# A change to a kernel

A Trainium2 kernel in raw Bass. Each change is traced through the code before it is run; then its result is given, and at the end why.

## The inputs

From the reference program:

~~~python
kernel_name = 'mk_cond_seq_d2_seqx_r2_2882f8'
~~~

The reference program's inputs, by name, type and shape:

~~~text
x: float32 [2, 2048, 512]
cond_1024: float32 [2, 512]
L0_cond_w_scale: float32 [512, 512]
L0_cond_w_offset: float32 [512, 512]
L0_cond_wq: float32 [512, 512]
L0_cond_wk: float32 [512, 512]
L0_cond_wv: float32 [512, 512]
L0_cond_wo: float32 [512, 512]
L0_cond_mlp_ln_scale: float32 [512]
L0_cond_w1: float32 [512, 2048]
L0_cond_w2: float32 [2048, 512]
L1_cond_attention_weights: float32 [512, 16]
L1_cond_temperature: float32 [1, 1, 16]
L1_cond_values: float32 [512, 16, 64]
L1_cond_operator: float32 [1024, 512]
L1_cond_ff1: float32 [1024, 512]
L1_cond_ff1_bias: float32 [1, 1, 512]
L1_cond_ff2: float32 [512, 512]
L1_cond_ff2_bias: float32 [1, 1, 512]
L1_cond_ln_gamma: float32 [512]
L1_cond_ln_beta: float32 [512]
~~~

## The kernel

This version passes the check below. Parts that the changes do not touch are left out, as marked.

~~~python
from contextlib import ExitStack
import concourse.bass as bass
import numpy as np
from concourse import mybir
F32 = mybir.dt.float32
F32R = mybir.dt.float32r
ACT = mybir.ActivationFunctionType
ALU = mybir.AluOpType
AX = mybir.AxisListType
P = 128
B, L, D = 2, 2048, 512
DC = D // P
NH, KD = 16, 32
G = P // KD
NG = NH // G
MLP = 2048
MC = MLP // P
TB = 512
NB = L // TB
TT = TB // P
LT = L // P
H2, K2 = 16, 64
HK = H2 * K2
HC = HK // P
S3 = 3 * KD
HD = KD // 2
QK = 2 * NG
EPS1 = 1e-5
# ... lines 29 to 37 stand in the diff
AHEAD = JOBS + 3
NA = B * NB
STACK = 16 * 2 * 3
def clear(nc, sems):
    sems = list(sems)
    with nc.Block() as block:
        @block.sync
        def _(sp):
            for s in sems[0::4]:
                sp.sem_clear(s)
        @block.scalar
        def _(act):
            for s in sems[1::4]:
                act.sem_clear(s)
        @block.vector
        def _(dve):
            for s in sems[2::4]:
                dve.sem_clear(s)
        @block.gpsimd
        def _(pool):
            for s in sems[3::4]:
                pool.sem_clear(s)
def phase(nc, ctx, names):
    return {n: ctx.enter_context(nc.semaphore(n)) for n in names.split()}
def prepare(nc, c, a):
    with ExitStack() as ctx:
        def sb(name, shape, dt=F32):
            return ctx.enter_context(nc.sbuf_tensor(name, shape, dt))
        wh, wl = sb("qkv_hi", [P, DC, 3 * D], F32R), sb("qkv_lo", [P, DC, 3 * D], F32R)
        tab = sb("rotary", [P, 2, L])
        wa, wb = sb("pre_wa", [P, DC, D]), sb("pre_wb", [P, DC, D])
        cond, b1 = sb("cond", [P, DC, B]), sb("b1_in", [P, DC])
        x, xn = sb("x_in_sb", [P, 2, TT, D]), sb("x_norm", [P, 2, TT, D])
        st, mv = sb("x_stats", [P, 2, TT, 6]), sb("x_mv", [P, 2, TT, 2])
        va, sd, rs = sb("x_var", [P, 2, TT]), sb("x_sd", [P, 2, TT]), sb("x_rstd", [P, 2, TT])
        hf = sb("h_full", [P, DC, TB])
        hh, hl = sb("h_hi", [P, 2, DC, TB], F32R), sb("h_lo", [P, 2, DC, TB], F32R)
        ra, rb, rot = sb("rot_a", [P, 2, TB]), sb("rot_b", [P, 2, TB]), sb("rotated", [P, 2, TB])
        rh, rl = sb("rot_hi", [P, 4, TB], F32R), sb("rot_lo", [P, 4, TB], F32R)
        vst = sb("v_stage", [P, 2, NG, TT, P])
        wps = sb("wp_stage", [P, 2, D])
        ps = ctx.enter_context(nc.psum_tensor("ps_pre", [P, 8, 512], F32))
        raw = vst[:].rearrange("p a g j n -> p a (g j n)")
        s = phase(nc, ctx, "pre_cond_in pre_w_in pre_ident_set pre_mem_set pre_vec_done pre_vec_out pre_tab_in0 pre_tab_in1 "
                           "pre_wq_in0 pre_wq_in1 pre_w_hi pre_w_lo pre_x_in0 pre_x_in1 pre_stats pre_aggr pre_var pre_root "
                           "pre_rstd pre_xn pre_turned pre_full pre_hi pre_lo pre_mm pre_rot_ops pre_rot pre_rhi pre_rlo "
                           "pre_v_out pre_wp_out pre_ff_in pre_op_in pre_b1_out "
                           "pre_st_h0 pre_st_h1 pre_st_h2 pre_st_h3 pre_st_l0 pre_st_l1 pre_st_l2 pre_st_l3 "
                           "pre_st_v0 pre_st_v1 pre_st_wp0 pre_st_wp1")
        s = {n[4:]: v for n, v in s.items()}
        clear(nc, s.values())
        uses = []
        for n in range(NA):
            uses += [("qk", n * QK + i) for i in range(QK)] + [("v", n * TT + j) for j in range(TT)]
            if n == 1:
                uses += [("b1", 0)]
            if n in (2, 3, 5, 6):
                uses += [("wp", (n - 2 - n // 4) * 2 + i) for i in range(2)]
        at_use = {u: i for i, u in enumerate(uses)}
        x_v = a["x"].rearrange("(n j p) f -> n p j f", n=NA, p=P)
        def bank(kind, number):
            return ps[:, 2 + at_use[kind, number] % 6, :]
        def wait_done(e, kind, number):
            e.wait_ge(s["mm"], at_use[kind, number] + 1)
        with nc.Block() as block:
            @block.sync
            def _(sp):
                def load_x(n):
                    if n >= 2:
                        sp.wait_ge(s["xn"], TT * (n - 1))
                    sp.dma_start(x[:, n % 2], x_v[n]).then_inc(s[f"x_in{n % 2}"], 16)
                def load_w(f):
                    if f >= 2:
                        sp.wait_ge(s["w_lo"], 2 * (f - 1))
                    sp.dma_start(raw[:, f % 2, 0:3 * D], a["wqkv"][:, f, :]).then_inc(s[f"wq_in{f % 2}"], 16)
                def load_tab(t0, t1, sem):
                    sp.dma_start(tab[:, :, t0:t1], a["rotary"][:, :, t0:t1]).then_inc(s[sem], 16)
                load_x(0)
                sp.dma_start(cond[:], a["condT"]).then_inc(s["cond_in"], 16)
                load_w(0)
# ... lines 118 to 126 left out
                for n in range(NA):
# ... lines 128 to 139 left out
                    for i in range(QK):
                        u = n * QK + i
                        for hl_at, sem, done, src in ((0, f"st_h{u % 4}", "rhi", rh), (1, f"st_l{u % 4}", "rlo", rl)):
                            sp.wait_ge(s[done], u + 1)
                            dst = a["qk"][i % 2, b, hl_at, (i // 2) * P:(i // 2 + 1) * P, cols]
                            sp.dma_start(dst, src[:, u % 4, :].bitcast(F32)).then_inc(s[sem], 16)
# ... lines 146 to 159 left out
            def _(pe):
                def wait_bank(kind, number):
# ... lines 162 to 164 left out
                    if i >= 6:
                        before, m = uses[i - 6]
                        sem, each = {"qk": ("rot_ops", 3), "v": ("v_out", 1), "wp": ("wp_out", 1), "b1": ("b1_out", 1)}[before]
                        pe.wait_ge(s[sem], each * (m + 1))
# ... lines 169 to 177 left out
                def wait_product(n, i, first):
                    if first and i == 0:
# ... lines 180 to 182 left out
                    if first and i == 1 and n == 0:
                        pe.wait_ge(s["w_lo"], 2 * DC)
                    if first and i == 2:
                        pe.wait_ge(s["lo"], DC * (n + 1))
                def project(n, i):
# ... lines 188 to 190 left out
                    for m, (w, h) in enumerate(((wh, hh), (wl, hh), (wh, hl))):
# ... lines 192 to 196 left out
                def values(n, j):
                    number = n * TT + j
                    wait_bank("v", number)
                    for m, (w, h) in enumerate(((wh, hh), (wl, hh), (wh, hl))):
# ... lines 201 to 223 left out
                for v, w in enumerate((wa, wb)):
# ... lines 225 to 247 left out
            def _(dve):
                def stats(n):
# ... lines 250 to 258 left out
                    nc.vector.tensor_scalar(va[:, n % 2], mv[:, n % 2, :, 1], EPS1, None, ALU.add).then_inc(s["var"], 1)
# ... lines 260 to 294 left out
                nc.vector.tensor_copy(c["offset"][:], ps[:, 7, n_vec:2 * n_vec]).then_inc(s["vec_out"], 1)
# ... lines 296 to 305 left out
                for n in range(NA):
# ... lines 307 to 314 left out
                    if n == 1:
                        wait_done(dve, "b1", 0)
                        b1b = b1[:].unsqueeze(2).broadcast_to([P, DC, B])
                        nc.vector.tensor_tensor(c["bias1"][:].rearrange("p (f b) -> p f b", b=B),
                                                bank("b1", 0)[:, 0:DC * B].rearrange("p (f b) -> p f b", b=B), b1b,
                                                ALU.add).then_inc(s["b1_out"], 1)
            @block.scalar
            def _(act):
                sc_v = c["scale"][:].rearrange("p (f b) -> p f b", b=B)
                of_v = c["offset"][:].rearrange("p (f b) -> p f b", b=B)
# ... lines 325 to 345 left out
                    nc.scalar.activation(rh[:, u % 4, :], rot[:, u % 2, :], ACT.Copy).then_inc(s["rhi"], 1)
                def keep_v(n, j):
                    number = n * TT + j
                    wait_done(act, "v", number)
                    if j == 0 and n >= 2:
                        act.wait_ge(s[f"st_v{n % 2}"], 16 * (n // 2))
                    if number == 0:
                        act.wait_ge(s["w_lo"], 2 * DC)
                    nc.scalar.activation(vst[:, n % 2, :, j, :], bank("v", number).rearrange("p (g n) -> p g n", g=NG),
                                         ACT.Copy).then_inc(s["v_out"], 1)
                root(0)
                for f in range(DC):
                    act.wait_ge(s[f"wq_in{f % 2}"], 16 * (f // 2 + 1))
                    for cols, scale in ((slice(0, D), float(D) ** -0.5), (slice(D, 3 * D), 1.0)):
                        nc.scalar.activation(wh[:, f, cols], raw[:, f % 2, cols], ACT.Copy, scale=scale)\
                            .then_inc(s["w_hi"], 1)
                    if f == 1:
                        act.wait_ge(s["vec_out"], 2)
                        affine(0, 0)
                        affine(0, 1)
                affine(0, 2)
                affine(0, 3)
                root(1)
                for n in range(NA):
                    for i in range(QK):
                        if i:
                            rotated_hi(n * QK + i - 1)
                        if n + 1 < NA and 2 <= i < 2 + DC:
                            affine(n + 1, i - 2)
                        if i == 6 and n + 2 < NA:
                            root(n + 2)
                    keep_v(n, 0)
                    rotated_hi(n * QK + QK - 1)
                    for j in range(1, TT):
                        keep_v(n, j)
                    if n in (2, 3, 5, 6):
                        for i in range(2):
                            m = (n - 2 - n // 4) * 2 + i
                            wait_done(act, "wp", m)
                            if m >= 2:
                                act.wait_ge(s[f"st_wp{m % 2}"], 16 * (m // 2))
                            nc.scalar.activation(wps[:, m % 2, :], bank("wp", m), ACT.Copy).then_inc(s["wp_out"], 1)
            @block.gpsimd
            def _(pool):
                def rotated_lo(u):
                    pool.wait_ge(s["rhi"], u + 1)
                    if u >= 4:
                        pool.wait_ge(s[f"st_l{u % 4}"], 16 * (u // 4))
                    nc.gpsimd.tensor_tensor(rl[:, u % 4, :], rot[:, u % 2, :], rh[:, u % 4, :].bitcast(F32),
                                            ALU.subtract).then_inc(s["rlo"], 1)
                nc.gpsimd.memset(c["ident"][:], 0.0).then_inc(s["mem_set"], 1)
                nc.gpsimd.memset(c["ones"][:], 1.0).then_inc(s["mem_set"], 1)
                pool.wait_ge(s["mem_set"], 2)
                nc.gpsimd.affine_select(out=c["ident"][:], in_=c["ident"][:], compare_op=ALU.not_equal, fill=1.0,
                                        base=0, pattern=[[-1, P]], channel_multiplier=1).then_inc(s["ident_set"], 1)
                for u in range(NA * QK):
                    pool.wait_ge(s["rot_ops"], 3 * (u + 1))
                    if u >= 2:
                        pool.wait_ge(s["rlo"], u - 1)
                    nc.gpsimd.tensor_tensor(rot[:, u % 2, :], ra[:, u % 2, :], rb[:, u % 2, :], ALU.add)\
                        .then_inc(s["rot"], 1)
                    if u:
                        rotated_lo(u - 1)
                rotated_lo(NA * QK - 1)
def plan(halves, attend, nexts):
    if not attend:
        return [{"half": 0, "b": 0, "w": j, "n": 0, "k": j, "job": (0, j)} for j in range(AHEAD)]
    steps = []
    for half, b in enumerate(halves):
        for w in range(STEPS):
            j = w + AHEAD
            job = (b, j) if j < STEPS else (1 - b, j - STEPS) if nexts[half] else None
            steps.append({"half": half, "b": b, "w": w, "n": w // LT, "k": w % LT, "job": job})
    return steps
def attend_groups(nc, c, a, g, s, t, ps, halves=(0, 1), attend=True, nexts=(True, True)):
    steps = plan(halves, attend, nexts)
    o_ps, l_ps = ps[:, 0, :], ps[:, 1, :]
    sT = [ps[:, 2 + i, :] for i in range(3)]
    mx = [ps[:, 5 + i, :] for i in range(3)]
    blocks = len(halves) * NB if attend else 0
# ... lines 426 to 433 stand in the diff
        return s[f"max_set{e % 2}"], 16 * G * (e // 2 + 1)
    clear(nc, s.values())
    with nc.Block() as block:
        @block.sync
        def _(sp):
            mx_uses, ended, ending = 0, 0, None
            loaded = {}
            def load_q(gq, b, n):
                cols = slice(n * TB, (n + 1) * TB)
                for part, hl in enumerate((0, 1, 0)):
                    for half in range(2):
                        src = a["qk"][0, b, hl, bass.ds(gq * P + half * 64, 64), cols].rearrange("(h i) t -> i h t", h=G)
                        at = part * KD + half * HD
                        sp.dma_start(t["qS"][at:at + HD, :, cols].bitcast(F32), src).then_inc(s[f"q_in{n}"], 16)
                loaded[f"q_in{n}"] = loaded.get(f"q_in{n}", 0) + STACK
            def load_k(gk, b):
                for part, hl in enumerate((0, 0, 1)):
                    for half in range(2):
                        src = a["qk"][1, b, hl, bass.ds(gk * P + half * 64, 64), :].rearrange("(h i) t -> i h t", h=G)
                        at = part * KD + half * HD
                        sp.dma_start(t["kS"][at:at + HD, b].bitcast(F32), src).then_inc(s["k_in"], 16)
                loaded["k_in"] = loaded.get("k_in", 0) + STACK
            def load_v(gv, b):
                sp.dma_start(t["v"][:, b].rearrange("p k n -> p (k n)"), a["v"][b, bass.ds(gv * P, P), :])\
                    .then_inc(s["v_in"], 16)
                loaded["v_in"] = loaded.get("v_in", 0) + 16
            def columns(i):
                b, n = halves[i // NB], i % NB
                return slice(b * L + n * TB, b * L + (n + 1) * TB)
            def store_values(i):
                cols = columns(i)
                sp.wait_ge(s["o_kept"], i + 1)
                sp.dma_start(a["yT"][bass.ds(g * P, P), cols], t["o"][:]).then_inc(s["y_stored"], 16)
            def store_sums(i):
                cols = columns(i)
                sp.wait_ge(s["l_kept"], i + 1)
                sp.dma_start(a["lS"][bass.ds(g * G, G), cols], t["l"][0::KD, :]).then_inc(s["l_stored"], 16)
            if not attend:
                load_q(g, 0, 0)
                load_k(g, 0)
                load_q(g, 0, 1)
                load_v(g, 0)
                load_q(g, 0, 2)
            for at, st in enumerate(steps):
                if attend:
                    w, b, base = st["w"], st["b"], st["half"] * STEPS
                    gn = g if b == 0 else g + 1
                    if w == 0:
                        if at:
                            sp.wait_ge(s["score"], G * base)
                        load_q(g, b, NB - 1)
                    if nexts[st["half"]]:
                        if w == 2:
                            load_k(gn, 1 - b)
                        if w == 4:
                            if base:
                                sp.wait_ge(s["pv"], base)
                            load_v(gn, 1 - b)
                        if w % LT == 1 and w > LT:
                            n = w // LT - 1
                            sp.wait_ge(s["score"], G * (base + LT * (n + 1)))
                            load_q(gn, 1 - b, n)
                if ending is not None:
                    e, n = ending
                    sp.wait_ge(s["mx_free"], mx_uses + (TT + 1 if st["job"] else 1))
                    mx_uses += 1
                    for h in range(G):
                        dst = t["qS"][S3:S3 + 1, h, n * TB:(n + 1) * TB].bitcast(F32)
                        sp.dma_start(dst.rearrange("a (j p) -> a j p", p=P),
                                     t["mT"][h * TT:(h + 1) * TT, e % 2, :].bitcast(F32))\
                            .then_inc(s[f"max_set{e % 2}"], 16)
                    ending = None
                if st["job"]:
                    mx_uses += TT
                    if at in ends:
                        ending = ended, st["job"][1] // JOBS
                        ended += 1
                if attend and at >= LT and at % LT == 3:
                    store_values(at // LT - 1)
                if attend and at >= LT and at % LT == LAST_AT + 3:
                    store_sums(at // LT - 1)
            if blocks:
                store_values(blocks - 1)
                store_sums(blocks - 1)
                sp.wait_ge(s["y_stored"], 16 * blocks)
                sp.wait_ge(s["l_stored"], 16 * blocks)
            for name, count in loaded.items():
                sp.wait_ge(s[name], count)
            for e in range(max(0, ended - 2), ended):
                sem, value = max_sem(e)
                sp.wait_ge(sem, value)
        @block.tensor
        def _(pe):
            mx_uses = 0
            def score(st, at, h):
                u = at * G + h
                if u >= 3:
                    pe.wait_ge(s["exp"], u - 2)
# ... lines 532 to 535 left out
            def wait_stacks(st):
# ... lines 537 to 539 left out
                if not attend:
# ... lines 541 to 551 left out
            def maxima(st, k):
# ... lines 553 to 558 left out
                n, h, q = j // JOBS, j // TT % G, j % TT
# ... lines 560 to 569 left out
            def values(w):
                n, k = w // LT, w % LT
                half = steps[w]["half"]
                pe.wait_ge(s["exp"], G * (w + 1))
                if k == 0 and n:
                    pe.wait_ge(s["o_kept"], n)
                if half and w % STEPS == 0:
                    pe.wait_ge(s["v_in"], 16 * half)
                for h in range(G):
                    rows = slice(h * KD, (h + 1) * KD)
                    mm = nc.tensor.matmul(o_ps[rows, :], t["v"][:, steps[w]["b"], k, rows],
                                          t["p"][:, w % PR, h, :], start=(k == 0), stop=(k == LT - 1))
                mm.then_inc(s["pv"], 1)
            def sums(w):
                n, k = w // LT, w % LT
                if k == PE_SUMS[0] and n:
                    pe.wait_ge(s["l_kept"], n)
                pe.wait_ge(s["exp"], G * (w + 1))
                for h in range(G):
                    mm = nc.tensor.matmul(l_ps[h * KD:(h + 1) * KD, :], c["ones"][:, 0:KD], t["p"][:, w % PR, h, :],
                                          start=(k == PE_SUMS[0]), stop=False)
                mm.then_inc(s["psum"], 1)
            def last_sums(n):
                pe.wait_ge(s["acc_done"], POOL_ADDS * (n + 1))
                for h in range(G):
                    mm = nc.tensor.matmul(l_ps[h * KD:(h + 1) * KD, :], c["ones"][:, 0:KD], t["acc"][:, n % 2, h, :],
                                          start=False, stop=True)
                mm.then_inc(s["sum_done"], 1)
            ended, ending = 0, None
            for at, st in enumerate(steps):
                if attend and st["k"] == 0 and at:
                    sem, value = max_sem(at // LT - 1)
                    pe.wait_ge(sem, value)
                for i in range(G):
                    if attend:
# ... lines 605 to 607 left out
                if attend and at:
                    values(at - 1)
                    if (at - 1) % LT in PE_SUMS:
                        sums(at - 1)
                    if at >= LT and at % LT == LAST_AT:
                        last_sums(at // LT - 1)
                if ending is not None:
                    turn_maxima(ending)
                    ending = None
                if at in ends:
                    ending = ended
                    ended += 1
            if attend:
                values(end - 1)
                last_sums(blocks - 1)
        @block.vector
        def _(dve):
            mx_uses, ended, ending = 0, 0, None
            def maxima(st, k):
                nonlocal mx_uses
                r = st["job"][1] % JOBS
                if r == 0 and k == 0 and ended:
                    dve.wait_ge(s["neg_max"], ended)
                dve.wait_ge(s["mx_full"], mx_uses + 1)
                nc.vector.tensor_reduce(t["pm"][:, r, k:k + 1], mx[mx_uses % 3], AX.X, ALU.max)\
                    .then_inc(s["mx_free"], 1)
                mx_uses += 1
            def end_maxima(e):
                dve.wait_ge(s["mx_free"], mx_uses)
                nc.vector.tensor_reduce(t["nm"][:, e % 2, :], t["pm"][:], AX.X, ALU.max, negate=True)\
                    .then_inc(s["neg_max"], 1)
            def keep_maxima(e):
                nonlocal mx_uses
                dve.wait_ge(s["mx_full"], mx_uses + 1)
                if e >= 2:
                    sem, value = max_sem(e - 2)
                    dve.wait_ge(sem, value)
                nc.vector.tensor_copy(t["mT"][:, e % 2, :], mx[mx_uses % 3][0:JOBS, 0:P]).then_inc(s["mx_free"], 1)
                mx_uses += 1
            for at, st in enumerate(steps):
                for i in range(TT if st["job"] else 0):
                    maxima(st, i)
                if ending is not None:
                    keep_maxima(ending)
                    ending = None
                if at in ends:
                    end_maxima(ended)
                    ending = ended
                    ended += 1
        @block.scalar
        def _(act):
            def exps(at, heads):
                for h in heads:
                    if at >= PR:
                        v = at - PR
                        if v % LT not in PE_SUMS:
                            act.wait_ge(s["acc_done"], added(v, h))
                        elif h == 0:
                            act.wait_ge(s["psum"], summed(v))
                        if h == 0:
                            act.wait_ge(s["pv"], v + 1)
                    act.wait_ge(s["score"], at * G + h + 1)
                    nc.scalar.activation(t["p"][:, at % PR, h, :], sT[(at * G + h) % 3], ACT.Exp)\
                        .then_inc(s["exp"], 1)
            def keep_values(n):
                act.wait_ge(s["pv"], LT * (n + 1))
                if n:
                    act.wait_ge(s["y_stored"], 16 * n)
                nc.scalar.activation(t["o"][:], o_ps, ACT.Copy).then_inc(s["o_kept"], 1)
            def keep_sums(n):
                act.wait_ge(s["sum_done"], n + 1)
                if n:
                    act.wait_ge(s["l_stored"], 16 * n)
                nc.scalar.activation(t["l"][:], l_ps, ACT.Copy).then_inc(s["l_kept"], 1)
            for at, st in enumerate(steps if attend else []):
                if at >= LT and at % LT == 1:
                    keep_values(at // LT - 1)
                if at >= LT and at % LT == LAST_AT + 1:
                    keep_sums(at // LT - 1)
                exps(at, range(G))
            if attend:
                keep_values(blocks - 1)
                keep_sums(blocks - 1)
        @block.gpsimd
        def _(pool):
# ... lines 693 to 711 stand in the diff
            return ctx.enter_context(nc.sbuf_tensor(name, shape, dt))
        t = dict(
            kS=sb("k_stack", [S3 + 1, B, G, L], F32R), qS=sb("q_stack", [S3 + 1, G, L], F32R),
            v=sb("v_tok", [P, B, LT, P]), p=sb("probs", [P, PR, G, TB]), acc=sb("prob_sums", [P, 2, G, TB]),
            pm=sb("part_max", [P, JOBS, L // TB]), nm=sb("neg_max_sb", [P, 2, JOBS]),
# ... lines 717 to 723 stand in the diff
        with nc.Fori(0, NG - 1) as g:
            attend_groups(nc, c, a, g, s, t, ps)
        attend_groups(nc, c, a, NG - 1, s, t, ps, nexts=(True, False))
def split_weights(nc, ctx, name, jobs, width):
    s = phase(nc, ctx, " ".join(f"{name}_{n}" for n in ("sw_in0", "sw_in1", "sw_hi", "sw_lo")))
    s = {n[len(name) + 1:]: v for n, v in s.items()}
    raw = ctx.enter_context(nc.sbuf_tensor(f"{name}_raw", [P, 2, width], F32))
    clear(nc, s.values())
    with nc.Block() as block:
        @block.sync
        def _(sp):
            for i, (src, _, _) in enumerate(jobs):
                if i >= 2:
                    sp.wait_ge(s["sw_lo"], i - 1)
                sp.dma_start(raw[:, i % 2, 0:src.shape[1]], src).then_inc(s[f"sw_in{i % 2}"], 16)
        @block.scalar
        def _(act):
            for i, (src, hi, _) in enumerate(jobs):
                act.wait_ge(s[f"sw_in{i % 2}"], 16 * (i // 2 + 1))
                nc.scalar.activation(hi, raw[:, i % 2, 0:src.shape[1]], ACT.Copy).then_inc(s["sw_hi"], 1)
        @block.vector
        def _(dve):
            for i, (src, hi, lo) in enumerate(jobs):
                dve.wait_ge(s["sw_hi"], i + 1)
                nc.vector.tensor_tensor(lo, raw[:, i % 2, 0:src.shape[1]], hi.bitcast(F32), ALU.subtract)\
                    .then_inc(s["sw_lo"], 1)
def prepare_out(nc, ctx, a, wh, wl, room):
    s = phase(nc, ctx, "wo_in0 wo_in1 wo_hi wo_lo wo_l_in wo_rl wo_rl_stored")
    lt, raw = room[:, 0, 0:2, :], room[:, 1, 0:2, :]
    l_v, r_v = (a[n].rearrange("h (c t) -> (h c) t", t=TB) for n in ("lS", "rl"))
    clear(nc, s.values())
    with nc.Block() as block:
        @block.sync
        def _(sp):
            sp.dma_start(lt[:, 0, :], l_v).then_inc(s["wo_l_in"], 16)
            for k in range(DC):
                if k >= 2:
                    sp.wait_ge(s["wo_lo"], k - 1)
                sp.dma_start(raw[:, k % 2, :], a["wo"][:, k, :]).then_inc(s[f"wo_in{k % 2}"], 16)
            sp.wait_ge(s["wo_rl"], 1)
            sp.dma_start(r_v, lt[:, 1, :]).then_inc(s["wo_rl_stored"], 16)
            sp.wait_ge(s["wo_rl_stored"], 16)
        @block.scalar
        def _(act):
            for k in range(DC):
                act.wait_ge(s[f"wo_in{k % 2}"], 16 * (k // 2 + 1))
                nc.scalar.activation(wh[:, k, :], raw[:, k % 2, :], ACT.Copy).then_inc(s["wo_hi"], 1)
        @block.vector
        def _(dve):
            dve.wait_ge(s["wo_l_in"], 16)
            nc.vector.reciprocal(lt[:, 1, :], lt[:, 0, :]).then_inc(s["wo_rl"], 1)
            for k in range(DC):
                dve.wait_ge(s["wo_hi"], k + 1)
                nc.vector.tensor_tensor(wl[:, k, :], raw[:, k % 2, :], wh[:, k, :].bitcast(F32), ALU.subtract)\
                    .then_inc(s["wo_lo"], 1)
def project_out(nc, c, a, w1h, w1l):
    with ExitStack() as ctx:
        def sb(name, shape, dt=F32):
            return ctx.enter_context(nc.sbuf_tensor(name, shape, dt))
        wh, wl = sb("wo_hi", [P, DC, D], F32R), sb("wo_lo", [P, DC, D], F32R)
        lns = sb("ln_scale_sb", [P, DC])
        x, xn = sb("po_x", [P, 2, TT, D]), sb("po_xn", [P, 2, TT, D])
        x1 = x
        yr, rt = sb("po_y", [P, 2, DC, TB]), sb("po_rl", [P, 2, DC, TB])
        yh, yl = sb("po_y_hi", [P, 2, DC, TB], F32R), sb("po_y_lo", [P, 2, DC, TB], F32R)
        h2 = sb("po_h2", [P, 4, TB])
        w1 = sb("po_w1", [P, B, MLP])
        st, mv = sb("po_stats", [P, TT, 6]), sb("po_mv", [P, TT, 2])
        va, sd, rs = sb("po_var", [P, TT]), sb("po_sd", [P, TT]), sb("po_rstd", [P, TT])
        ps = ctx.enter_context(nc.psum_tensor("ps_out", [P, 8, 512], F32))
        with ExitStack() as inner:
            prepare_out(nc, inner, a, wh, wl, rt)
        s = phase(nc, ctx, "po_ln_in po_x_in0 po_x_in1 po_w1_in0 po_w1_in1 po_w1_hi po_w1_lo po_y_c0 po_y_c1 po_y_c2 po_y_c3 "
                           "po_y_in0 po_y_in1 po_r_in0 po_r_in1 po_y_n po_y_hi po_y_lo po_mm po_x1 po_stats po_aggr "
                           "po_var po_root po_rstd po_xn po_turned po_h2 po_x1_stored0 po_x1_stored1 "
                           "po_h2_stored0 po_h2_stored1 po_h2_stored2 po_h2_stored3")
        s = {n[3:]: v for n, v in s.items()}
        with nc.Fori(0, B) as b:
            x_v = a["x"][bass.ds(b * L, L), :].rearrange("(n j p) f -> n p j f", n=NB, p=P)
            x1_v = a["x1"][bass.ds(b * L, L), :].rearrange("(n j p) f -> n p j f", n=NB, p=P)
# ... lines 804 to 807 left out
            with nc.Block() as block:
                @block.sync
                def _(sp):
                    sp.dma_start(lns[:], a["ln_scale"]).then_inc(s["ln_in"], 16)
                    def load(n):
# ... lines 813 to 816 left out
                        for f in range(DC):
                            if n == 0:
                                sp.dma_start(yr[:, 0, f], y_v[0][:, f]).then_inc(s[f"y_c{f}"], 16)
                            src = r_v[f * G:(f + 1) * G, n * TB:(n + 1) * TB].unsqueeze(1).broadcast_to([G, KD, TB])
# ... lines 821 to 883 left out
                def _(dve):
# ... lines 885 to 893 left out
                    for n in range(NB):
# ... lines 895 to 897 left out
                        for j in range(TT):
                            u = n * TT + j
                            dve.wait_ge(s["mm"], u + 1)
                            nc.vector.tensor_tensor(x1[:, n % 2, j, :], ps[:, u % 4, :], x[:, n % 2, j, :], ALU.add)\
# ... lines 902 to 910 left out
                        nc.vector.tensor_scalar(va[:], mv[:, :, 1], EPS1, None, ALU.add).then_inc(s["var"], 1)
# ... lines 912 to 937 left out
                def _(pe):
# ... lines 939 to 947 left out
                    for n in range(NB):
                        pe.wait_ge(s["y_hi"], DC * (n + 1))
                        for j in range(TT):
# ... lines 951 to 954 left out
                            for i, (y, w) in enumerate(((yh, wh), (yh, wl), (yl, wh))):
# ... lines 956 to 965 left out
def mlp(nc, c, a, w1h, w1l):
    with ExitStack() as ctx:
# ... lines 968 to 992 left out
        with nc.Fori(0, B * NB // NM) as it:
# ... lines 994 to 998 left out
            with nc.Block() as block:
# ... lines 1000 to 1056 left out
                def _(dve):
# ... lines 1058 to 1078 left out
                    for n in range(NM):
# ... lines 1080 to 1096 left out
                        for j in range(TT):
                            nc.vector.tensor_tensor(z[:, j, :], ps[:, j, :], x1[:, j, :], ALU.add)\
# ... lines 1099 to 1110 left out
                def _(pe):
                    def up(n, m):
# ... lines 1113 to 1117 left out
                        for i, (w, h) in enumerate(((w1h, hh), (w1l, hh), (w1h, hl))):
# ... lines 1119 to 1124 left out
                    def down(n, m):
# ... lines 1126 to 1129 left out
                        for i, (g, w) in enumerate(((gh, w2h), (gh, w2l), (gl, w2h))):
# ... lines 1131 to 1148 left out
                    def logits(n):
                        pe.wait_ge(s["zT_hi"], DC * (n + 1))
                        pe.wait_ge(s["zf"], DC * (n + 1))
                        for i, (w, zz) in enumerate(((awh, zh), (awl, zh), (awh, zl))):
# ... lines 1153 to 1203 left out
def average_setup(nc, ctx, a, w):
# ... lines 1205 to 1235 left out
    with nc.Block() as block:
        @block.sync
        def _(sp):
# ... lines 1239 to 1244 left out
            for i, (src, _, _) in enumerate(jobs):
# ... lines 1246 to 1259 left out
        def _(act):
            for i, (src, hi, _) in enumerate(jobs):
                act.wait_ge(s[f"w_in{i % RAW}"], 16 * (i // RAW + 1))
                nc.scalar.activation(hi, raw[:, i % RAW, 0:src.shape[1]], ACT.Copy).then_inc(s["w_hi"], 1)
                if i == 0:
                    act.wait_ge(s["scale"], 1)
                    nc.scalar.activation(lg[:], lg[:], ACT.Exp, bias=nb[:], scale=tmp[:]).then_inc(s["exp"], 1)
        @block.vector
        def _(dve):
# ... lines 1269 to 1274 left out
            dve.wait_ge(s["exp"], 1)
            nc.vector.tensor_tensor(den[:], lg[:], cnt[:], ALU.mult).then_inc(s["cnt"], 1)
            dve.wait_ge(s["cnt"], 1)
            nc.vector.tensor_scalar(den[:], den[:], EPS_ATT, None, ALU.add).then_inc(s["gden"], 1)
# ... lines 1279 to 1294 left out
def average_sequence(nc, c, a, b, s, ps, w, t):
# ... lines 1296 to 1315 left out
    def bank(*use):
        return ring[uses.index(use) % 3]
    def wait_bank(pe, *use):
        u = uses.index(use)
# ... lines 1320 to 1323 left out
    with nc.Block() as block:
# ... lines 1325 to 1353 left out
        def _(pe):
            def open_relu(n):
                pe.wait_ge(s["zT_hi"], DC * (n + 1))
                for m in range(DC):
                    if n:
                        pe.wait_ge(s["rf"], DC * (n - 1) + m + 1)
                    for i, (x, y) in enumerate(((w["fh"], xh), (w["fl"], xh), (w["fh"], xl))):
# ... lines 1361 to 1366 left out
            def running_sums(n):
                pe.wait_ge(s["z_hi"], TT * (n + 1))
                for f in range(DC):
                    wait_bank(pe, "cf", n, f)
                    for i, x in enumerate((xh, xl)):
# ... lines 1372 to 1379 left out
            def values(n, h):
                v = n * HC + h
                wait_bank(pe, "af", n, h)
                for i, (x, y) in enumerate(((w["vh"], ch), (w["vl"], ch), (w["vh"], cl))):
# ... lines 1384 to 1395 left out
            def gated(n, h):
                v = n * HC + h
                pe.wait_ge(s["a_hi"], v + 1)
                for m in range(DC):
                    for i, (x, y) in enumerate(((w["wh"], ah), (w["wl"], ah), (w["wh"], al))):
# ... lines 1401 to 1405 left out
            def rows_out(n, j):
                pe.wait_ge(s["r_hi"], DC * (n + 1))
                wait_bank(pe, "t", n, j)
                for i, (x, y) in enumerate(((sh, w["eh"]), (sh, w["el"]), (sl, w["eh"]))):
# ... lines 1410 to 1434 left out
        def _(act):
# ... lines 1436 to 1471 left out
            for n in range(NB + 1):
# ... lines 1473 to 1480 left out
                if n:
                    for i, js in enumerate(HALVES if n == NB else (slice(0, TT),)):
# ... lines 1483 to 1497 left out
        def _(dve):
# ... lines 1499 to 1502 left out
            def rows_in(n, js):
                for j in js:
                    dve.wait_ge(s["ff"], n * TT + j + 1)
                    dve.wait_ge(s["zb"], n * TT + j + 1)
                    nc.vector.tensor_tensor(z[:, n % 2, j, :], bank("t", n, j), z[:, n % 2, j, :], ALU.add)\
# ... lines 1508 to 1511 left out
            def variance(n, js=slice(0, TT)):
# ... lines 1513 to 1516 left out
                nc.vector.tensor_scalar(t["va"][:, js], t["mv"][:, js, 1], EPS2, None, ALU.add).then_inc(s["var"], 1)
# ... lines 1518 to 1580 left out
        def _(pool):
            def shifted(n, j):
                pool.wait_ge(s["ga"], n * TT + j + 1)
                nc.gpsimd.tensor_tensor(z[:, n % 2, j, :], z[:, n % 2, j, :], w["be"][:], ALU.add)\
                    .then_inc(s["o"], 1)
            for n in range(NB + 1):
# ... lines 1587 to 1597 left out
                for h in range(HC if n < NB else 0):
# ... lines 1599 to 1604 left out
                    if h >= HC - TT:
                        j = h - (HC - TT)
                        pool.wait_ge(s["z_lo"], TT * n + j + 1)
                        nc.gpsimd.tensor_tensor(z[:, n % 2, j, :], z[:, n % 2, j, :], w["b2"][:], ALU.add)\
# ... lines 1609 to 1611 left out
def program(nc, a, stop=9):
    def scratch(name, shape):
        return nc.dram_tensor(name, shape, F32).ap()
    a = dict(a, qk=scratch("qk", (2, B, 2, NG * P, L)), v=scratch("v", (B, NG * P, LT * P)),
# ... lines 1616 to 1618 left out
    with ExitStack() as ctx:
        def sb(name, shape, dt=F32):
            return ctx.enter_context(nc.sbuf_tensor(name, shape, dt))
        c = {"ident": sb("ident", [P, P]), "ones": sb("ones", [P, KD]), "scale": sb("scale_all", [P, DC * B]),
             "offset": sb("offset_all", [P, DC * B]), "bias1": sb("bias1_all", [P, DC * B])}
# ... lines 1624 to 1639 left out
def rotary_table():
    freq = (np.float32(10000.0) ** (-np.arange(0, KD, 2, dtype=np.float32) / np.float32(KD))).astype(np.float32)
    grid = (np.arange(L, dtype=np.float32)[:, None] * freq[None, :]).astype(np.float64).T
    cos, sin = np.tile(np.cos(grid), (2 * G, 1)), np.tile(np.sin(grid), (2 * G, 1))
    sin[P // 2:] *= -1.0
    return np.ascontiguousarray(np.stack([cos, sin], 1).astype(np.float32))
def by_halves(w):
    return w.reshape(D, NG, G, HD, 2).transpose(0, 1, 4, 2, 3).reshape(D, D)
# ... lines 1648 to 1688 left out
~~~

## The check

Each version is built for the chip and then run in the instruction-level simulator with its race detector on. The run must end, and the outputs must be finite and agree with the reference within bounds. A version can fail by a data race, a semaphore race, a deadlock, NaN or inf, wrong values, a read of memory that it has not written, or a refusal by the build. The simulator fills memory that was never written with NaN and refuses most reads of bytes that still belong to an earlier tile.

## Change 1, to the kernel above

~~~diff
--- before.py
+++ after.py
@@ -29,9 +29,11 @@
 EPS2 = 1e-6
 EPS_ATT = 1e-30
 PR = 8
-PE_SUMS = (6, 8, 10, 12, 14)
-POOL_SUMS = tuple(k for k in range(LT) if k not in PE_SUMS)
-POOL_ADDS = G * (len(POOL_SUMS) - 1)
+PE_SUMS = (8, 14)
+PAIRS = (0, 3, 6, 9, 12)
+POOL_FIRST = 2
+POOL_ROUNDS = ((5, 0), (5, 5), (8, 3), (11, 6), (11, 11), (14, 9), (15, 15), (17, 12))
+POOL_ADDS = G * len(POOL_ROUNDS)
 LAST_AT = 4
 STEPS = NB * LT
 JOBS = G * TT
@@ -426,8 +428,12 @@
     ends = [at for at, st in enumerate(steps) if st["job"] and st["job"][1] % JOBS == JOBS - 1]
     end = len(steps) if attend else 0
     def added(w, h):
-        k = max(w % LT, POOL_SUMS[1])
-        return w // LT * POOL_ADDS + G * (POOL_SUMS.index(k) - 1) + h + 1
+        k = w % LT - (w % LT - 1 in PAIRS)
+        r = 0 if k == POOL_FIRST else [x for _, x in POOL_ROUNDS].index(k)
+        return w // LT * POOL_ADDS + G * r + h + 1
+    def pair_sem(n, k):
+        m = n * len(PAIRS) + PAIRS.index(k)
+        return s[f"paired{m % 2}"], 16 * (m // 2 + 1)
     def summed(w):
         return w // LT * len(PE_SUMS) + PE_SUMS.index(w % LT) + 1
     def max_sem(e):
@@ -693,19 +699,38 @@
             if not attend:
                 nc.gpsimd.memset(t["kS"][S3:S3 + 1].bitcast(F32), 1.0).then_inc(s["ones_set"], 1)
                 pool.wait_ge(s["ones_set"], 1)
-            for at in range(end):
-                n, k = at // LT, at % LT
-                for h in range(G if k in POOL_SUMS[1:] else 0):
-                    pool.wait_ge(s["exp"], at * G + h + 1)
+            def add_pair(n, k):
+                w = n * LT + k
+                pool.wait_ge(s["exp"], G * (w + 2))
+                pool.wait_ge(s["pv"], w + 1)
+                sem, value = pair_sem(n, k)
+                nc.gpsimd.dma_start(t["p"][:, w % PR], t["p"][:, (w + 1) % PR], accum_op=ALU.add).then_inc(sem, 16)
+            def add_round(n, r):
+                k = POOL_ROUNDS[r][1]
+                w = n * LT + k
+                if k in PAIRS:
+                    sem, value = pair_sem(n, k)
+                    pool.wait_ge(sem, value)
+                for h in range(G):
+                    pool.wait_ge(s["exp"], w * G + h + 1)
                     x = t["acc"][:, n % 2, h, :]
-                    if k == POOL_SUMS[1]:
+                    if r == 0:
                         if n >= 2:
                             pool.wait_ge(s["sum_done"], n - 1)
-                        first = t["p"][:, POOL_SUMS[0] % PR, h, :]
+                        first = t["p"][:, POOL_FIRST % PR, h, :]
                     else:
-                        pool.wait_ge(s["acc_done"], added(at, h) - G)
+                        pool.wait_ge(s["acc_done"], n * POOL_ADDS + G * (r - 1) + h + 1)
                         first = x
-                    nc.gpsimd.tensor_tensor(x, first, t["p"][:, at % PR, h, :], ALU.add).then_inc(s["acc_done"], 1)
+                    nc.gpsimd.tensor_tensor(x, first, t["p"][:, w % PR, h, :], ALU.add).then_inc(s["acc_done"], 1)
+            for at in range(end + LT if attend else 0):
+                n, k = at // LT, at % LT
+                if at < end and k - 2 in PAIRS:
+                    add_pair(n, k - 2)
+                for r, (offset, _) in enumerate(POOL_ROUNDS):
+                    if offset == k and at < end:
+                        add_round(n, r)
+                    if offset == LT + k and n:
+                        add_round(n - 1, r)
 def attention(nc, c, a):
     with ExitStack() as ctx:
         def sb(name, shape, dt=F32):
@@ -717,7 +742,7 @@
             mT=sb("max_turned", [JOBS, 2, P], F32R), o=sb("o_sb", [P, TB]), l=sb("l_sb", [P, TB]))
         ps = ctx.enter_context(nc.psum_tensor("ps_att", [P, 8, 512], F32))
         names = ("q_in0 q_in1 q_in2 q_in3 k_in v_in mx_full mx_free neg_max max_set0 max_set1 score exp pv psum acc_done "
-                 "sum_done o_kept l_kept y_stored l_stored ones_set")
+                 "paired0 paired1 sum_done o_kept l_kept y_stored l_stored ones_set")
         s = phase(nc, ctx, " ".join("at_" + n for n in names.split()))
         s = {n[3:]: v for n, v in s.items()}
         attend_groups(nc, c, a, 0, s, t, ps, attend=False)
~~~

### Trace

1. Hunks in order.
 - Constants: `PE_SUMS = (8, 14)`, `PAIRS`, `POOL_FIRST`, eight `POOL_ROUNDS`; `POOL_ADDS` becomes 4·8 = 32. `POOL_SUMS` goes.
 - `added` is rewritten and `pair_sem` is new, using `paired0`/`paired1`.
 - The pool body: `add_pair` is an accumulating DMA between slots of `t["p"]`; `add_round` does the `acc` additions; the loop runs `end + LT` trips.
 - The name list gains two semaphores. No buffer grows.

2. Coverage of the 16 key tiles. The pairs give 0+1, 3+4, 6+7, 9+10, 12+13. Rounds read x = 0, 5, 3, 6, 11, 9, 15, 12, and round 0 also takes tile 2 as `first`. PE takes 8 and 14. That is 10 + 4 + 2 = 16, each once, so the denominators are complete.

3. `added`. k=1 maps to 0, 4 to 3, 7 to 6, 10 to 9, 13 to 12; k=2 gives r=0; 5, 11 and 15 stand in the list themselves. Tiles 8 and 14 never get there, since `v % LT not in PE_SUMS` guards the call. No `.index` fails. The count n·32 + 4r + h + 1 matches the issue order: round 7 of block n comes at pool step 16n+17, round 0 of block n+1 at step 16n+21.

4. Does the DMA overwrite p[w] while something still reads it? `pool.wait_ge(s["exp"], G * (w + 2))` covers the writes of tiles w and w+1. `pool.wait_ge(s["pv"], w + 1)` covers PE's `values(w)`, which reads slot w; the increment sits on its last matmul, and the Trainium skill's TensorE page states that matmuls complete in program order. `sums` never reads a paired tile. `values(w+1)` may still be reading slot w+1, but the DMA only reads that one. Closed.

5. Does ScalarE overwrite a slot under the DMA? For tile 0, `exps(8, h)` waits on `added(0, h)` = h+1. Round 0's addition follows `pool.wait_ge(sem, value)` on the pair semaphore at full 16, so the DMA has landed and the Pool read is complete. For tile 1, `exps(9, h)` waits on the same round, after the DMA read its source. Tiles 12 and 13 (slots 4 and 5) wait at ScalarE steps 20 and 21 on round 7. The `pv` wait for v remains. No overlap is left here.

6. Round 0 waits on exp only for w·4+h+1 with w = 16n, yet reads slot 2 as `first`. Who has ordered tile 2? At pool step k=5, `k - 2 in PAIRS` holds (3), so `add_pair(n, 3)` runs before the rounds and waits on exp ≥ 4·(16n+5), which covers tiles 0 to 4. Tile 2 is therefore written when round 0 reads it. Slot 2 is next written at tile 10, which waits on `added(2, h)`, round 0 itself. Since 16n is a multiple of 8, the slot is 2 in every block.

7. `acc` order. Round r ≥ 1 waits on acc_done n·32 + 4(r−1) + h + 1, the same head's previous addition. Round 0 for n ≥ 2 waits on `sum_done` n−1, so `last_sums(n-2)` has read that half of `acc`. `last_sums(n)` waits on 32(n+1), reached only by round 7's last head.

8. Can a pair semaphore be met by the wrong DMA? The skill's DMA page warns about two DMAs in flight on one semaphore. Number m = 5n + index. Issue steps are 2, 5, 8, 11, 14; the wait steps of those pairs are 5, 8, 11, 14, 17. m=2 is issued at step 8, after m=0 was awaited at step 5; m=3 at step 11, after m=1 at 8; m=4 at 14, after m=2 at 11; m=5 at 18, after m=3 at 14; m=6 at 21, after m=4 at 17. At most one is in flight per semaphore. Values are 16, 32, and so on, up to 320 for 40 pairs. Closed.

9. Deadlock, first block. ScalarE step 8 needs round 0, at pool step 5, which needs exp up to tile 4 and pv 4. PE issues `values(3)` at its step 4. ScalarE step 11 needs round 2 (tile 3) at pool step 8: exp 32, pv 7, no later tile. Step 13 needs tile 5, pool step 5. Step 14 needs tile 6 at pool step 11, whose pair 9 needs exp 44 and pv 10: tiles through 10 only. Step 17 needs tile 9 from pool step 14, which asks for exp 56 and pv 13.

10. Block crossing. ScalarE step 20 needs round 7 at pool step 17; everything the pool waits on up to there is exp ≤ 64 and pv ≤ 13. PE step 20 runs `last_sums(0)`, needing the same round. ScalarE's `keep_sums(0)` at step 21 follows. Pool step 18 needs pv 17, that is `values(16)` after `o_kept` 1, which ScalarE gives at step 17. PE's `sums(24)` at step 25 waits on `l_kept` 1. No cycle.

11. Tail. end = 128 with eight blocks: trips 128 to 143 have n = 8; at k=1, `offset == LT + k and n` runs `add_round(7, 7)`. `at < end` stops new pairs. The final `last_sums(7)` gets 256. With `attend` false the range is empty. All pair DMAs are awaited within the block, so the next `clear` finds none pending.

12. `l_ps`: start=True at k=8, then k=14, then `acc` with start=False; each head has its own 32-partition quadrant, so the clears are separate.

13. Legality. The DMA is issued from `nc.gpsimd`, F32 to F32, SBUF to SBUF, 2048 elements per partition; the DMA page ties accumulation to the software generator, which is this queue. Its warning about accumulates beside other accesses to the same bytes is met by steps 4 and 5. Source and target slots are disjoint: (0,1), (3,4), (6,7), (1,2), (4,5). Pair 9 writes slot 1 holding tile 9, after round 0 consumed the tile 0+1 pair. The names `paired0`/`paired1` are created in the list. No printed line still uses `POOL_SUMS`; the left-out PE lines are not guessed at.

14. Weighing: no fault follows from the printed lines. The riskiest access is the in-place accumulate on p[w], closed by the `pv` wait before it and the pair wait ahead of `acc_done`; next is tile 2 in round 0, closed by `add_pair(n, 3)`. The forecast is a pass.

Verdict before the run: it passes the check (chance of passing: 88 in 100).

### Result

The version failed with a semaphore race.

~~~text
SemaphoreRace: Pool (I-10943) drains, which waits for semaphore $162 at_paired0 to reach 640, the software DGE's count for the DMAs it queued on it, but the semaphore is at 320 after being decremented or cleared without a dma_reset: on hardware Pool is still waiting (dma_reset the semaphore before clearing it).
~~~

## Trying a fix

The message says that Pool's drain waits for `at_paired0` to reach 640, the software DGE's own count, while the semaphore stands at 320. A trip of `nc.Fori(0, NG - 1)` issues 40 pair DMAs, 20 per semaphore, each adding 16: 320. The next trip's `clear(nc, s.values())` zeroes the semaphore but not the DGE's count, so the second trip ends at 320 against 640. The `nc.gpsimd.dma_start` in `add_pair` set this off. `paired1` has the same slip, and so has any later phase that reuses either number after the last group. The repair must reset the DGE's count before each clear. The end of the Pool body suits: Pool has already waited for both final 320s, and only Pool waits on these semaphores.

~~~diff
--- before.py
+++ after.py
@@ -732,4 +732,9 @@
                     if offset == LT + k and n:
                         add_round(n - 1, r)
+            if attend:
+                for i in range(2):
+                    number = s[f"paired{i}"].num
+                    pool.dma_reset(range(number, number + 1))
+                    pool.sem_clear(s[f"paired{i}"])
 def attention(nc, c, a):
     with ExitStack() as ctx:
~~~

Each group now ends with the DGE's count and the semaphore both at zero, so every trip starts afresh and a later phase inherits nothing. All increments have landed by then; the next `clear` only clears zero again. `dma_reset` gets a range of one semaphore number, whose attribute `num` no printed line shows, and that is one risk. The other is a fault in a later group or phase that the first one hid. Waits, counts and buffers stay unchanged. Chance of passing: 74 in 100.

The patched version passed the check.

The run confirms that resetting and clearing both pair semaphores at the end of Pool's body removes the mismatch of count and clear, with all later phases passing; the patched version was not run on a chip. It cures the fault, adds no semaphore wait to the code and takes back no part of the change. Without the added `sem_clear`, the next `clear`, or a later phase's, would zero the semaphores as well.

## Why change 1 failed

The deciding rule comes from the message: a semaphore on which Pool has queued software DGE DMAs needs a `dma_reset` if it is cleared and Pool then queues more DMAs on it, because the DGE keeps its own count, which `sem_clear` leaves alone. Landed data does not settle that count.

Before the change, the printed lines of `attend_groups` issue their DMAs from `sp` only, and no printed line shows a DMA issued by Pool, so plain clears sufficed.

By the message a chip is harmed too: "on hardware Pool is still waiting". That was not run.

The trace in hindsight. Step 11 went wrong: "All pair DMAs are awaited within the block, so the next `clear` finds none pending." It assumed that landed DMAs make a clear safe, and asked nothing about the count that the software DGE keeps for a semaphore across clears. Step 8 numbered the pairs within one call only and never carried the semaphore into the next trip.

The printed code showed the ingredients: `nc.gpsimd.dma_start(...)` with `.then_inc(sem, 16)` on Pool, `clear` made only of `sem_clear`, and `nc.Fori(0, NG - 1)` repeating it with a further call after. The `dma_reset` rule itself stands in no printed line before the result, so code alone could raise the question but not answer it.

Step 13 tested the DMA's operands and queue but not what its queue requires of a cleared semaphore. Steps 4 to 7 hold, and the patched version leaves their waits as they were.

To carry over. When a change makes Pool issue DMAs on a semaphore that is cleared afterwards, by a repeated call or by a later phase, check for a `dma_reset` between the last such DMA and the clear, and compare the total queued since the last reset with the semaphore's value; awaiting each DMA is not enough.
